# A change to a kernel

A Trainium2 kernel in raw Bass. Each change is traced through the code before it is run; then its result is given, and at the end why.

## The inputs

From the reference program:

~~~python
kernel_name = 'mk_sandwich_d1_jaxref_r8_8c529c'
~~~

The reference program's inputs, by name, type and shape:

~~~text
L0_attn_queries: float32 [8, 512, 128]
L0_attn_keys: float32 [1, 512, 128]
L0_attn_values: float32 [1, 512, 128]
L0_attn_Wq_w: float32 [128, 128]
L0_attn_Wq_b: float32 [128]
L0_attn_Wk_w: float32 [128, 128]
L0_attn_Wk_b: float32 [128]
L0_attn_Wv_w: float32 [128, 128]
L0_attn_Wv_b: float32 [128]
L0_ffn_in_proj_w: float32 [384, 128]
L0_ffn_in_proj_b: float32 [384]
L0_ffn_out_proj_w: float32 [128, 128]
L0_ffn_out_proj_b: float32 [128]
L0_ffn_ln1_g: float32 [128]
L0_ffn_ln1_b: float32 [128]
L0_ffn_ln2_g: float32 [128]
L0_ffn_ln2_b: float32 [128]
L0_ffn_wg: float32 [128, 8]
L0_ffn_w1: float32 [8, 128, 512]
L0_ffn_b1: float32 [8, 512]
L0_ffn_w2: float32 [8, 512, 128]
L0_ffn_b2: float32 [8, 128]
~~~

## The kernel

This version passes the check below. Parts that the changes do not touch are left out, as marked.

~~~python
import math
import numpy as np
P = 128
D = 128
B = 8
S = 512
G = S // P
# ... lines 8 to 13 stand in the diff
QB = 4
NQ = NH * B // QB
TC = S // P
PARTS = 3
PRODUCTS = [(0, 0), (1, 0), (2, 0), (0, 1), (1, 1), (0, 2)]
# ... lines 19 to 24 left out
QPG = 2
# ... lines 26 to 30 left out
        self.engine, self.sem, self.passed, self.base, self.n = engine, sem, passed, 0, 0
    def done(self, ins):
        ins.then_inc(self.sem, 1)
        self.n += 1
        return ins
    def wait(self):
        if isinstance(self.base, int):
            self.engine.wait_ge(self.sem, self.base + self.n)
        else:
            hold(self.engine, self.sem, self.base + self.n, self.passed)
    def enter(self, i, per):
        self.fixed, self.per, self.base, self.n = self.base + self.n, per, i * per + (self.base + self.n), 0
    def leave(self, times):
        assert self.n == self.per, (self.n, self.per)
        self.base, self.n = self.fixed + times * self.per, 0
def build(nc, x, keys, values, wq, bq, wk, bk, wv, bv, win, bin_, wout, bout,
# ... lines 47 to 52 left out
    ADD, SUB, MUL, MAX = ALU.add, ALU.subtract, ALU.mult, ALU.max
    with ExitStack() as ctx:
        def sb(name, shape, dt=F32):
            return ctx.enter_context(nc.sbuf_tensor(name, shape, dt))
        def sem(name):
            return ctx.enter_context(nc.semaphore(name))
        q_dram = nc.dram_tensor("q_parts_dram", (PARTS, P, B * S), BF16, kind="Internal").ap()
        k_dram = nc.dram_tensor("k_rows_dram", (NH, KROWS, S), BF16, kind="Internal").ap()
        a_dram = nc.dram_tensor("attended_dram", (B, NH, DH + 1, S), F32, kind="Internal").ap()
        inv_dram = nc.dram_tensor("inverses_dram", (NH // G, S // D, B, D), F32, kind="Internal").ap()
        ps = ctx.enter_context(nc.psum_tensor("ps", [P, 8, 512], F32))
        X = sb("X", [P, G, B, D])
        XN = sb("XN", [P, G, B, D])
        w_in = sb("w_in", [P, 7, D])
        wT = sb("wT", [P, 7, D])
        bias_col = sb("bias_col", [P, 6])
        bv_row = sb("bv_row", [P, D])
        rows = sb("rows", [P, 5, D])
        wg_sb = sb("wg_sb", [P, E])
        w1T = sb("w1T", [P, 2, FC, D])
# ... lines 73 to 79 stand in the diff
        ident16 = sb("ident16", [P, P], BF16)
        upper = sb("upper", [P, P], BF16)
        all_ones = sb("all_ones", [P, P], BF16)
        same_row = sb("same_row", [P, P])
        first_e = sb("first_e", [P, T * E])
        first_t = sb("first_t", [P, T * E])
        space1, space2, space3 = sb("space1", [P, 4096]), sb("space2", [P, 6144]), sb("space3", [P, 4096])
        space4, space5, space6 = sb("space4", [P, 4096]), sb("space5", [P, 4096]), sb("space6", [P, 4096])
        space7, space8 = sb("space7", [P, 2048]), sb("space8", [P, 2048])
        def view(space, lo, dims, dt=F32, parts=P):
            n = int(np.prod(dims))
            words = n if dt == F32 else n // 2
            v = space[0:parts, lo:lo + words]
            if dt != F32:
                v = v.bitcast(dt)
            names = "abcd"[:len(dims)]
            if len(dims) == 1:
                return v
            return v.rearrange(f"p ({' '.join(names)}) -> p {' '.join(names)}", **dict(zip(names[1:], dims[1:])))
        featT = view(space1, 0, [B, S])
        INV = view(space1, 3072, [B, D])
        YT = view(space1, 0, [G, B, P])
        YT_tiles = view(space1, 0, [G, NT, B, 16])
        q_parts = view(space2, 0, [PARTS, B * S], BF16)
# ... lines 104 to 113 stand in the diff
        v_heads = view(space5, 2048, [TC, NH, 32])
        OT = view(space5, 0, [G, B, P])
        kv_in = view(space6, 0, [2, TC, D])
        kvT = view(space6, 1024, [2, S])
        k_rest = view(space6, 2048, [2, S])
        k_parts = view(space6, 3072, [PARTS, S], BF16)
# ... lines 120 to 128 stand in the diff
        den_sb = sb("den_sb", [P, D])
        st6p = sb("st6p", [P, B, 6])
# ... lines 131 to 139 left out
        st6 = sb("st6", [P, B, 6])
        small = sb("small", [P, 5, B])
        SC = sb("SC", [P, 2 * G, 16, B])
        PC = sb("PC", [P, 2 * G, 16, B])
        mx, sm2 = sb("mx", [P, 2 * G, 16]), sb("sm2", [P, 2 * G, 16])
# ... lines 145 to 163 stand in the diff
        s_ql = [sem(f"stack_loaded{j}") for j in range(4)]
        s_full, s_free = sem("rows_scored"), sem("rows_reduced")
        s_split, s_shift = sem("max_split"), sem("shift_loaded")
        s_sc, s_pr = sem("columns_scored"), sem("probs_ready")
        s_v = sem("v_head_ready")
        s_pv, s_pve = sem("pv_ready"), sem("pv_evacuated")
        s_ast = [sem("attended_stored0"), sem("attended_stored1")]
# ... lines 171 to 179 stand in the diff
        (s_ex, s_ext, s_et, s_av, s_ot) = (sem(n) for n in
            ("probs2_spread", "probs2_turned", "probs2T_copied", "attended2_ready", "attended2_copied"))
        (s_op, s_n3, s_y1, s_lg, s_oh, s_ge, s_cnt, s_gate) = (sem(n) for n in
            ("out_projected", "norm3_done", "y1_ready", "logits_ready", "expert_masks_ready", "gate_exp_done",
             "tokens_counted", "weights_ready"))
        (s_xp, s_we, s_moe, s_n4, s_aff, s_n5, s_y2, s_out) = (sem(n) for n in
# ... lines 186 to 196 stand in the diff
            mean, diff, var, inv = (small[:, j, :] for j in range(4))
            ch.done(dve.tensor_tensor(mean, me, mo, ADD))
            ch.done(dve.tensor_tensor(diff, me, mo, SUB))
            ch.done(dve.tensor_tensor(var, m2e, m2o, ADD))
            ch.wait()
            ch.done(dve.scalar_tensor_tensor(small[:, 4, :], diff, D / 4.0, diff, MUL, MUL))
            ch.done(dve.tensor_scalar(mean, mean, 0.5, None, MUL))
            ch.wait()
            ch.done(dve.tensor_tensor(var, var, small[:, 4, :], ADD))
            ch.wait()
            dve.tensor_scalar(var, var, 1.0 / D, EPS, MUL, ADD).then_inc(s_var, 1)
            dve.wait_ge(s_sd, k + 1)
# ... lines 209 to 216 stand in the diff
            act.activation(small[:, 2, :], small[:, 2, :], ACT.Sqrt).then_inc(s_sd, 1)
        def project_q(act, b):
# ... lines 219 to 232 stand in the diff
            sp.wait_ge(s_out, 16 * G)
        def pool_norm(pool, ch, src, dst):
# ... lines 235 to 266 left out
        def pool_input(pool, ch, g):
# ... lines 268 to 270 left out
            pool.tensor_tensor(XN[:, g], A[:, g], bcast(rows[:, 4, :], B), ADD).then_inc(s_r3, 1)
# ... lines 272 to 274 left out
        def dve_statistics(dve, ready, g, src):
            hold(dve, ready, g + 1, s_passed_dve)
            for b in range(B):
# ... lines 278 to 285 stand in the diff
                if not isinstance(g, int):
                    hold(pool, s_ext, 2 * q - 2, s_passed_pool)
                for h in range(NH2):
                    pool.tensor_tensor(
                        EX[:, half, 4 * h:4 * h + 4, :].rearrange("p t (m n) -> p t m n", n=16),
                        PC[:, q, 4 * h:4 * h + 4, :].rearrange("p t (m o) -> p t m o", o=1).broadcast_to([P, 4, B, 16]),
                        same_row[:].rearrange("p (o m n) -> p o m n", o=1, n=16).broadcast_to([P, 4, B, 16]),
# ... lines 293 to 305 stand in the diff
            with pool.Fori(0, G) as g:
                hold(pool, s_n3, g + 1, s_passed_pool)
# ... lines 308 to 310 left out
                pool.tensor_tensor(A[:, g], A[:, g], bcast(rows[:, 1, :], B), ADD).then_inc(s_y1, 1)
# ... lines 312 to 335 left out
        def back_end_pe(pe):
# ... lines 337 to 340 left out
            def project(g):
# ... lines 342 to 344 left out
                for j, first in ((3, 6), (4, 4)):
                    for half in range(2):
                        mm = pe.matmul(ps[:, first + half, :], wT[:, j, :], same(YT[:, g])[:, half * 512:half * 512 + 512],
                                       start=True, stop=True)
                    mm.then_inc(s_pj, 1)
                pe.wait_ge(s_qkv, 3 * g + 1)
                for t in range(NT):
                    mm = pe.matmul(ps[:, 6 + t // 4, (t % 4) * P:(t % 4 + 1) * P], YT[:, g, t, :],
# ... lines 353 to 386 stand in the diff
                    pe.wait_ge(s_msk, q)
                for t in range(4):
                    for h in range(NH2):
                        rows_h = slice(HD2 * h, HD2 * h + HD2)
                        mm = pe.matmul(ps[:, h, t * P:(t + 1) * P], QF[rows_h, g % 2, 4 * half + t, :],
                                       KF[rows_h, g % 2, 4 * half + t, :], start=True, stop=True)
                mm.then_inc(s_s2, 1)
            pe.wait_ge(s_pve, NQ)
# ... lines 395 to 401 stand in the diff
                if q + 1 < 2 * G:
                    scores2(q + 1)
                for pair in range(2):
# ... lines 405 to 407 left out
                    for k in range(8):
                        mm = pe.transpose(ps[:, 4 + 2 * pair + k // 4, (k % 4) * P:(k % 4 + 1) * P],
# ... lines 410 to 431 left out
            for g in range(G):
                pe.wait_ge(s_yt, 2 * G + 2 * g + 2)
                for b in range(B):
                    col = (g * B + b) * E
                    mm = pe.matmul(ps[:, 0, col:col + E], YT[:, g, b, :], wg_sb[:], start=True, stop=True)
            mm.then_inc(s_lg, 1)
# ... lines 438 to 444 stand in the diff
                    pe.wait_ge(s_gate, 1)
                if t >= 4:
                    pe.wait_ge(s_we, t - 3)
                for half in range(2):
                    pe.matmul(ps[:, bank + half, :], ones_stack[:], c_stack[:, half * 512:half * 512 + 512],
                              start=True, stop=False)
                    mm = pe.matmul(ps[:, bank + half, :], YT[:, t // B, t % B, :],
# ... lines 452 to 454 left out
        def back_end_act(act):
            def project(g):
                act.wait_ge(s_t, g + 1)
                for half in range(2):
                    act.copy(YT_tiles[:, g, :, 4 * half:4 * half + 4, :].rearrange("p t b n -> p b t n"),
                             ps[:, 4 + half, :].rearrange("p (b t n) -> p b t n", b=4, n=16)).then_inc(s_yt, 1)
                for j, dst, first in ((0, QF, 6), (1, KF, 4)):
                    act.wait_ge(s_pj, 3 * g + j + 1)
                    act.activation(same(dst[:, g % 2]), ps[:, first:first + 2, :].rearrange("p a b -> p (a b)"),
                                   ACT.Identity, bias=bias_col[:, 3 + j:4 + j]).then_inc(s_qkv, 1)
                act.wait_ge(s_pj, 3 * g + 3)
# ... lines 466 to 478 stand in the diff
                               ACT.Exp, scale=1.0 / math.sqrt(HD2)).then_inc(s_e2, 1)
            softmax_exp(0)
            for q in range(2 * G):
                g, half = q // QPG, q % QPG
# ... lines 483 to 498 left out
            for g in range(G):
                act.wait_ge(s_t, G + g + 1)
                for half in range(2):
                    act.copy(same(YT[:, g, 4 * half:4 * half + 4]), ps[:, 2 * g + half, :]).then_inc(s_yt, 1)
            act.wait_ge(s_oh, 1)
            act.activation(gexp[:], lsub[:], ACT.Exp).then_inc(s_ge, 1)
# ... lines 505 to 513 stand in the diff
                                  bcast(same_row[:], 16), MUL).then_inc(s_msk, 1)
                hold(dve, s_msk, q + 1, s_passed_dve)
                ch.done(dve.tensor_reduce(SC[:, q], SM[:].rearrange("p a (m n) -> p a m n", n=16), AX.X, ADD))
# ... lines 517 to 521 left out
            def normalise(q):
# ... lines 523 to 527 left out
                dve.tensor_tensor(PC[:, q], PC[:, q], sm2[:, q].rearrange("p (a o) -> p a o", o=1).broadcast_to([P, 16, B]),
                                  MUL).then_inc(s_soft, 1)
# ... lines 530 to 534 left out
            for g in range(G):
# ... lines 536 to 542 stand in the diff
            ch.done(dve.tensor_reduce(lmax[:], L, AX.X, MAX))
            ch.wait()
            ch.done(dve.tensor_tensor(lsub[:].rearrange("p (t e) -> p t e", e=E), L, over_e(lmax), SUB))
# ... lines 546 to 577 left out
            for t in range(T):
# ... lines 579 to 582 left out
                dve.tensor_tensor(SE[:, t % 4], ps[:, bank:bank + 2, :].rearrange("p a (e d) -> p (a e) d", d=D),
                                  weight[:, t * E:(t + 1) * E].rearrange("p (e o) -> p e o", o=1).broadcast_to([P, E, D]),
                                  MUL).then_inc(s_we, 1)
# ... lines 586 to 619 stand in the diff
                r = 0
                for n in (3, 2, 1):
                    src = q_dram[0:n, bass_ds(lo, DH), qs]
                    sp.dma_start(q_stack[r * DH:(r + n) * DH, buf, :], src).then_inc(s_ql[buf], 16)
                    r += n
                src = k_dram[bass_ds(head, 1), :, :].rearrange("o r t -> (o r) t")
                sp.dma_start(k_plain[0:KROWS, buf, :], src).then_inc(s_ql[buf], 16)
                sp.dma_start(k_shift[0:KROWS, buf, :], src).then_inc(s_ql[buf], 16)
# ... lines 628 to 634 left out
            def load_attended(g):
                for par in range(2):
                    sp.wait_ge(s_ast[par], 64 * 4 * (g + 1))
                for h in range(NH // G):
# ... lines 639 to 642 left out
                    sp.dma_start(den_sb[32 * h:32 * h + 32], den.rearrange("b h o (j f) -> (h o j) b f", f=D)).then_inc(s_dl, 16)
# ... lines 644 to 646 left out
            def load_inverses(g):
                sp.wait_ge(s_rs, 16 * (g + 1))
# ... lines 649 to 657 stand in the diff
                kappa = 4 * i + kk
                if not last or kk == 0:
                    if not (isinstance(i, int) and kappa == 0):
# ... lines 661 to 680 left out
            group(G - 1)
# ... lines 682 to 693 stand in the diff
            ch = Chain(pool, s_pc, s_passed_pool)
            ch.done(pool.memset(ident[:], 0.0))
# ... lines 696 to 701 left out
            ch.done(pool.affine_select(out=ident[:], in_=ident[:], compare_op=ALU.not_equal, fill=1.0, base=0,
                                       pattern=[[-1, P]], channel_multiplier=1))
            pool.affine_select(out=upper[:], in_=upper[:], compare_op=ALU.is_ge, fill=0.0, base=0,
# ... lines 705 to 714 stand in the diff
            pool.memset(q_stack, 0.0).then_inc(s_const, 1)
# ... lines 716 to 718 left out
            ch.done(pool.affine_select(out=k_shift[:], in_=k_shift[:], compare_op=ALU.is_gt, fill=-1.0, base=SHIFT_ROW,
                                       pattern=[[0, 4], [0, S]], channel_multiplier=-1))
# ... lines 721 to 724 left out
            def split_max(count, par):
# ... lines 726 to 732 left out
                ch.wait()
# ... lines 734 to 739 stand in the diff
            pool.memset(first_e[:].rearrange("p (t e) -> p t e", e=E)[:, :, 0:1], 0.0).then_inc(s_const, 1)
            pool.memset(first_t[:].rearrange("p (e t) -> p e t", t=T)[:, :, 0:1], 0.0).then_inc(s_const, 1)
            pool.wait_ge(s_vb, TC)
# ... lines 743 to 748 stand in the diff
                if kk % 2 == 0 and not (last and kk == 2):
                    if not (isinstance(i, int) and 4 * i + kk == 0):
                        hold(pool, s_pv, 4 * i + kk, s_passed_pool)
# ... lines 752 to 775 left out
        PV = 7
        @block.tensor
        def _(pe):
# ... lines 779 to 790 stand in the diff
            pe.matmul(ps[:, 4, :], wT[:, 1, :], kvT[:, 0, :], start=True, stop=True).then_inc(s_kp, 1)
            for c in range(TC):
# ... lines 793 to 809 stand in the diff
                for j in range(2):
                    lo = bb * S + (2 * pair + j) * P
                    mm = pe.matmul(ring(n)[:, j, :], q_stack[:, quad_buf, lo:lo + P], k_plain[:, quad_buf, :],
                                   start=True, stop=True)
                mm.then_inc(s_full, 1)
# ... lines 815 to 824 left out
            def multiply_v(par, head_par, tc):
                for bb in range(QB):
                    mm = pe.matmul(ps[32 * bb:32 * bb + 32, PV, :], v_head[:, head_par, tc, :],
                                   probs[:, par, bb, :], start=(tc == 0), stop=(tc == TC - 1))
                if tc == TC - 1:
                    mm.then_inc(s_pv, 1)
            pe.wait_ge(s_ql[0], 80)
            pe.wait_ge(s_qe, B)
            n = 0
            for bb in range(QB):
# ... lines 835 to 840 stand in the diff
                    score_rows(n, 1, bb, pair, n - 1)
                    n += 1
                if bb == 0:
                    turn_max(n, 0, n - 1, 1)
# ... lines 845 to 850 stand in the diff
                n0 = 17 + 9 * kk
# ... lines 852 to 888 left out
        def _(act):
            w_row = [wq, wk, wv]
            for j in range(3):
                act.dma_start(w_in[:, j, :], w_row[j]).then_inc(s_w, 16)
            act.dma_start(kv_in[:, 0], keys.rearrange("o (c p) f -> p (o c) f", p=P)).then_inc(s_kv, 16)
# ... lines 894 to 923 stand in the diff
                    act.activation(probs[:, par, bb, :], ps[:, col_bank((u + bb) % 64), :], ACT.Exp,
# ... lines 925 to 942 left out
            back_end_act(act)
# ... lines 944 to 952 stand in the diff
            ch.done(dve.tensor_tensor(k_rest[:, 1], k_rest[:, 0], k_parts[:, 0], SUB))
            ch.wait()
            ch.done(dve.tensor_copy(k_parts[:, 1], k_rest[:, 1]))
# ... lines 956 to 962 stand in the diff
            dve.wait_ge(s_vset, 2)
# ... lines 964 to 973 stand in the diff
                ch.wait()
# ... lines 975 to 980 stand in the diff
                dve.tensor_reduce(row_max[:, par, c:c + 2], ring(n), AX.X, MAX).then_inc(s_free, 1)
            def copy_turned(n, par, waits):
                dve.wait_ge(s_full, waits)
                src = ps[0:PARTS * QB * TC, 2 * (n % 2), 0:P // 2].bitcast(BF16)
                dve.tensor_copy(max_turned[:, par, :], src).then_inc(s_free, 1)
            n = 0
            for bb in range(QB):
# ... lines 988 to 993 stand in the diff
                    n += 1
# ... lines 995 to 1047 left out
~~~

## The check

Each version is built for the chip and then run in the instruction-level simulator with its race detector on. The run must end, and the outputs must be finite and agree with the reference within bounds. A version can fail by a data race, a semaphore race, a deadlock, NaN or inf, wrong values, a read of memory that it has not written, or a refusal by the build. The simulator fills memory that was never written with NaN and refuses most reads of bytes that still belong to an earlier tile.

## Change 1, to the kernel above

~~~diff
--- before.py
+++ after.py
@@ -8,6 +8,7 @@
 NH, DH = 16, 8
 NH2, HD2 = 4, 32
 E, FF = 8, 512
+E2 = E // 2
 FC = FF // P
 CAP = B * S // E
 T = G * B
@@ -73,7 +74,11 @@
         b1_sb = sb("b1_sb", [E, FF])
         b1T = sb("b1T", [P, FC, E])
         W = sb("W", [P, E, D])
-        c_parts = sb("c_parts", [1, PARTS, E * D], BF16)
+        cT = sb("cT", [P, E])
+        b2_sb = sb("b2_sb", [E, D])
+        c_row = sb("c_row", [E, D])
+        c_rest = sb("c_rest", [E, D])
+        c_parts = sb("c_parts", [E, PARTS, D], BF16)
         c_stack = sb("c_stack", [KPAD, E * D], BF16)
         ones_stack = sb("ones_stack", [KPAD, P], BF16)
         ident = sb("ident", [P, P])
@@ -104,10 +109,10 @@
         QF, KF, VT = (view(space2, k * 2 * B * P, [2, NT, P]) for k in range(3))
         SE = view(space2, 0, [4, E, D])
         q_stack = view(space3, 0, [4, QB * S], BF16, KPAD)
-        w1_sb = view(space3, 0, [E, FF])
         EX = view(space3, 0, [QPG, 16, P])
+        w1_sb = view(space4, 0, [E2, FF])
+        w2_sb = view(space4, E2 * FF, [E2, FC, D])
         probs = view(space4, 0, [2, QB, S])
-        w2_sb = view(space4, 0, [E, FC, D])
         ET = view(space4, 0, [QPG, 16, P])
         qf = view(space5, 0, [2, S])
         rest = view(space5, 1024, [2, S])
@@ -120,9 +125,6 @@
         A = view(space6, 0, [G, B, D])
         k_plain = view(space7, 0, [4, S], BF16, KPAD)
         k_shift = view(space7, 1024, [4, S], BF16, KPAD)
-        b2_sb = view(space7, 0, [E * D], F32, 1)
-        c_row = view(space7, 1024, [E * D], F32, 1)
-        c_rest = b2_sb
         SM = view(space8, 0, [16, P])
         lsub, gexp, eq, cum, place = (view(space8, k * T * E, [T * E]) for k in range(5))
         tot, incl = (view(space8, k * T * E, [E, B, G]) for k in (5, 6))
@@ -145,19 +147,20 @@
         lmax, gate = sb("lmax", [P, T]), sb("gate", [P, T])
         weight = sb("weight", [P, T * E])
         mask1 = sb("mask1", [P, T * E], BF16)
-        s_x = [sem(f"x_loaded{g}") for g in range(G)]
-        s_kv, s_w, s_b, s_w1, s_w2, s_bc = sem("kv_loaded"), sem("w_loaded"), sem("b_loaded"), sem("w1_loaded"), sem("w2_loaded"), sem("rows_loaded")
-        s_b2 = sem("b2_loaded")
+        s_x = [sem(f"x_loaded{u}") for u in range(4)]
+        s_kv, s_w, s_b, s_w1, s_w2, s_bc = (sem(n) for n in
+            ("kv_loaded", "w_loaded", "b_loaded", "w1_loaded", "w2_loaded", "bv_row_loaded"))
+        s_b1, s_b2, s_rows = sem("b1_loaded"), sem("b2_loaded"), sem("rows_loaded")
         s_passed_pool, s_passed_dve, s_passed_pe = sem("passed_pool"), sem("passed_dve"), sem("passed_pe")
         s_const = sem("constants_set")
-        s_pc, s_dc, s_ac = sem("pool_chain"), sem("dve_chain"), sem("act_chain")
+        s_pc, s_dc = sem("pool_chain"), sem("dve_chain")
         s_wt, s_wtc = sem("w_turned"), sem("wT_copied")
         s_kvt, s_kvtc = sem("kv_turned"), sem("kvT_copied")
         s_kp, s_kpe = sem("k_projected"), sem("k_evacuated")
         s_vp, s_vpe = sem("v_projected"), sem("v_evacuated")
         s_ks, s_kst = sem("k_split"), sem("k_stored")
         s_xn, s_xt, s_xtc = sem("x_normed"), sem("x_turned"), sem("xT_copied")
-        s_qp, s_qe, s_qs, s_qst = sem("q_projected"), sem("q_evacuated"), sem("q_split"), sem("q_stored")
+        s_qp, s_qe, s_qs, s_qst = sem("q_projected"), sem("q_evacuated"), sem("q_split"), [sem("q_stored0"), sem("q_stored1")]
         s_var, s_sd = sem("variance_ready"), sem("deviation_ready")
         s_vb = sem("v_biased")
         s_vset = sem("v_heads_set")
@@ -171,9 +174,10 @@
         (s_al, s_dl, s_rc, s_rs, s_rb, s_r1, s_st, s_r2, s_n2, s_r3) = (sem(n) for n in
             ("attended_loaded", "denominators_loaded", "inverses_ready", "inverses_stored", "inverses_loaded",
              "residual1_added", "statistics_ready", "residual2_added", "encoder_input_ready", "out_bias_added"))
-        (s_b1t, s_b1c, s_w1t, s_w1c, s_W, s_Wc) = (sem(n) for n in
+        (s_b1t, s_b1c, s_w1t, s_w1c, s_wu, s_Wc) = (sem(n) for n in
             ("b1_turned", "b1T_copied", "w1_turned", "w1T_copied", "w12_multiplied", "W_copied"))
-        (s_csum, s_csplit, s_cl) = (sem(n) for n in ("c_row_ready", "c_split", "c_loaded"))
+        (s_cT, s_ct, s_csum, s_csplit, s_cl) = (sem(n) for n in
+            ("cT_copied", "c_turned", "c_row_ready", "c_split", "c_loaded"))
         (s_t, s_yt, s_pj, s_qkv) = (sem(n) for n in ("tokens_turned", "tokensT_copied", "qkv_projected", "qkv_copied"))
         (s_s2, s_msk, s_sub, s_e2, s_soft) = (sem(n) for n in
             ("scores2_ready", "scores2_masked", "scores2_less_max", "exp2_done", "softmax2_done"))
@@ -186,11 +190,12 @@
             ("experts_done", "experts_weighed", "experts_summed", "norm4_done", "affine2_done", "norm5_done",
              "output_ready", "output_stored"))
         same = lambda t: t.rearrange("p a b -> p (a b)")
+        UNITS = [[(g, b) for g in gs for b in bs] for bs in (range(0, QB), range(QB, B)) for gs in (range(0, 2), range(2, 4))]
         x_tok = x.rearrange("b (g p) f -> g p b f", p=P)
         out_tok = out.rearrange("b (g p) f -> g p b f", p=P)
         def norm(dve, ch, k, src, dst):
             for b in range(B):
-                ins = dve.bn_stats(st6[:, b, :], src[:, b, :])
+                ins = dve.bn_stats(st6[:, b, :], src(b))
             ch.done(ins)
             ch.wait()
             me, m2e, mo, m2o = (st6[:, :, j] for j in (1, 2, 4, 5))
@@ -209,8 +214,10 @@
             ch.done(dve.reciprocal(inv, var))
             ch.wait()
             for b in range(B):
-                ins = dve.tensor_scalar(dst[:, b, :], src[:, b, :], small[:, 0, b:b + 1], small[:, 3, b:b + 1], SUB, MUL)
+                ins = dve.tensor_scalar(dst(b), src(b), small[:, 0, b:b + 1], small[:, 3, b:b + 1], SUB, MUL)
             return ins
+        def tiles(t, g):
+            return lambda b: t[:, g, b, :]
         NORM = 8
         def root(act, k):
             act.wait_ge(s_var, k + 1)
@@ -219,14 +226,60 @@
             act.wait_ge(s_qp, b + 1)
             if b >= 2:
                 act.wait_ge(s_qs, b - 1)
-            act.activation(qf[:, b % 2], ps[:, b, :], ACT.Relu, bias=bias_col[:, 0:1]).then_inc(s_ac, 1)
-            act.activation(q_parts[:, 0, b * S:(b + 1) * S], ps[:, b, :], ACT.Relu,
+            act.activation(qf[:, b % 2], ps[:, b % QB, :], ACT.Relu, bias=bias_col[:, 0:1])
+            act.activation(q_parts[:, 0, b * S:(b + 1) * S], ps[:, b % QB, :], ACT.Relu,
                            bias=bias_col[:, 0:1]).then_inc(s_qe, 1)
+        W1T_BANK, W_BANK, C_BANK = 6, 5, 4
+        def turn_b1(pe):
+            for c in range(FC):
+                mm = pe.transpose(ps[:, C_BANK, c * E:(c + 1) * E], b1_sb[:, c * P:(c + 1) * P], ident[0:E, 0:E])
+            mm.then_inc(s_b1t, 1)
+        def fold_weights(pe, r):
+            pe.wait_ge(s_w1, 16 * (r + 1))
+            pe.wait_ge(s_w2, 16 * (r + 1))
+            def turn_w1(e):
+                if e >= 2:
+                    pe.wait_ge(s_w1c, e - 1)
+                for c in range(FC):
+                    mm = pe.transpose(ps[:, W1T_BANK + e % 2, c * P:(c + 1) * P],
+                                      w1_sb[:, e % E2, c * P:(c + 1) * P], ident[:])
+                mm.then_inc(s_w1t, 1)
+            turn_w1(E2 * r)
+            pe.wait_ge(s_b1c, 1)
+            if r:
+                pe.wait_ge(s_Wc, r)
+            for j in range(E2):
+                e = E2 * r + j
+                if j + 1 < E2:
+                    turn_w1(e + 1)
+                for c in range(FC):
+                    pe.matmul(ps[:, C_BANK, 64 + e:64 + e + 1], w2_sb[:, j, c, :], b1T[:, c, e:e + 1],
+                              start=(c == 0), stop=(c == FC - 1))
+                pe.wait_ge(s_w1c, e + 1)
+                for c in range(FC):
+                    mm = pe.matmul(ps[:, W_BANK, j * D:(j + 1) * D], w1T[:, e % 2, c, :], w2_sb[:, j, c, :],
+                                   start=(c == 0), stop=(c == FC - 1))
+                mm.then_inc(s_wu, 1)
+        def turn_c(pe):
+            pe.wait_ge(s_cT, 1)
+            pe.transpose(ps[0:E, C_BANK, 128:128 + P], cT[:], ident[:]).then_inc(s_ct, 1)
+        def copy_weights(act, r):
+            if r == 0:
+                act.wait_ge(s_b1t, 1)
+                act.copy(b1T[:].rearrange("p c e -> p (c e)"), ps[:, C_BANK, 0:FC * E]).then_inc(s_b1c, 1)
+            for e in range(E2 * r, E2 * r + E2):
+                act.wait_ge(s_w1t, e + 1)
+                if e >= 2:
+                    act.wait_ge(s_wu, e - 1)
+                act.copy(w1T[:, e % 2], ps[:, W1T_BANK + e % 2, :]).then_inc(s_w1c, 1)
+        def copy_folded(act, r):
+            act.wait_ge(s_wu, E2 * (r + 1))
+            act.copy(W[:, E2 * r:E2 * r + E2].rearrange("p e d -> p (e d)"), ps[:, W_BANK, :]).then_inc(s_Wc, 1)
+            if r == 1:
+                act.copy(cT[:], ps[:, C_BANK, 64:64 + E]).then_inc(s_cT, 1)
         def bcast(row, k):
             return row.rearrange("p (o f) -> p o f", o=1).broadcast_to([P, k, D])
         def back_end_sp(sp):
-            sp.wait_ge(s_csplit, 1)
-            sp.dma_start(c_stack[0:PARTS, :], c_parts[0:1, :, :]).then_inc(s_cl, 16)
             for g in range(G):
                 sp.wait_ge(s_y2, g + 1)
                 sp.dma_start(out_tok[g], A[:, g]).then_inc(s_out, 16)
@@ -278,8 +331,6 @@
                 ins = dve.bn_stats(st6p[:, b, :], src[:, g, b, :])
             ins.then_inc(s_st, 1)
         def back_end_pool(pool, ch):
-            pool.wait_ge(s_W, 1)
-            pool.wait_ge(s_csum, 1)
             def spread(g, half):
                 q = QPG * g + half
                 hold(pool, s_soft, q + 1, s_passed_pool)
@@ -293,13 +344,6 @@
                         MUL).then_inc(s_ex, 1)
             for half in range(QPG):
                 spread(0, half)
-            ch.done(pool.tensor_copy(c_parts[:, 0], c_row))
-            ch.wait()
-            ch.done(pool.tensor_tensor(c_rest, c_row, c_parts[:, 0], SUB))
-            ch.wait()
-            ch.done(pool.tensor_copy(c_parts[:, 1], c_rest))
-            ch.wait()
-            pool.tensor_tensor(c_parts[:, 2], c_rest, c_parts[:, 1], SUB).then_inc(s_csplit, 1)
             with pool.Fori(1, G) as g:
                 for half in range(QPG):
                     spread(g, half)
@@ -353,34 +397,6 @@
                                    wT[:, 5, :], start=True, stop=True)
                 mm.then_inc(s_pj, 1)
                 pe.wait_ge(s_qkv, 3 * g + 3)
-            def weights():
-                for c in range(FC):
-                    mm = pe.transpose(ps[:, 6, c * E:(c + 1) * E], b1_sb[:, c * P:(c + 1) * P], ident[0:E, 0:E])
-                mm.then_inc(s_b1t, 1)
-                pe.wait_ge(s_w1, 16)
-                pe.wait_ge(s_w2, 16)
-                def turn_w1(e):
-                    if e >= 2:
-                        pe.wait_ge(s_w1c, e - 1)
-                    for c in range(FC):
-                        mm = pe.transpose(ps[:, e % 2, c * P:(c + 1) * P], w1_sb[:, e, c * P:(c + 1) * P], ident[:])
-                    mm.then_inc(s_w1t, 1)
-                turn_w1(0)
-                pe.wait_ge(s_b1c, 1)
-                for e in range(E):
-                    if e + 1 < E:
-                        turn_w1(e + 1)
-                    pe.wait_ge(s_w1c, e + 1)
-                    lo = (e % 4) * D
-                    for c in range(FC):
-                        pe.matmul(ps[:, 2 + e // 4, lo:lo + D], w1T[:, e % 2, c, :], w2_sb[:, e, c, :],
-                                  start=(c == 0), stop=(c == FC - 1))
-                    for c in range(FC):
-                        mm = pe.matmul(ps[0:1, 4 + e // 4, lo:lo + D], b1T[:, c, e:e + 1], w2_sb[:, e, c, :],
-                                       start=(c == 0), stop=(c == FC - 1))
-                mm.then_inc(s_W, 1)
-                pe.wait_ge(s_Wc, 1)
-                pe.wait_ge(s_csum, 1)
             def scores2(q):
                 g, half = q // QPG, q % QPG
                 if q >= 1:
@@ -395,7 +411,6 @@
             pe.wait_ge(s_pr, NQ * 16)
             project(0)
             project(1)
-            weights()
             scores2(0)
             for q in range(2 * G):
                 g, half = q // QPG, q % QPG
@@ -438,7 +453,7 @@
             pe.wait_ge(s_oh, 1)
             pe.matmul(ps[:, 1, 0:T * E], upper[:], mask1[:], start=True, stop=True)
             pe.matmul(ps[:, 2, 0:T * E], all_ones[:], mask1[:], start=True, stop=True).then_inc(s_cnt, 1)
-            pe.wait_ge(s_cl, 16)
+            pe.wait_ge(s_cl, 16 * PARTS)
             for t in range(T):
                 bank = 2 * ((t + 2) % 4)
                 if t == 2:
@@ -466,13 +481,6 @@
                 act.copy(same(VT[:, g % 2]), ps[:, 6:8, :].rearrange("p a b -> p (a b)")).then_inc(s_qkv, 1)
             project(0)
             project(1)
-            act.wait_ge(s_b1t, 1)
-            act.copy(b1T[:].rearrange("p c e -> p (c e)"), ps[:, 6, 0:FC * E]).then_inc(s_b1c, 1)
-            for e in range(E):
-                act.wait_ge(s_w1t, e + 1)
-                act.copy(w1T[:, e % 2], ps[:, e % 2, :]).then_inc(s_w1c, 1)
-            act.wait_ge(s_W, 1)
-            act.copy(W[:].rearrange("p e d -> p (e d)"), ps[:, 2:4, :].rearrange("p a b -> p (a b)")).then_inc(s_Wc, 1)
             def softmax_exp(q):
                 act.wait_ge(s_sub, q + 1)
                 act.activation(PC[:, q].rearrange("p a b -> p (a b)"), SC[:, q].rearrange("p a b -> p (a b)"),
@@ -505,9 +513,6 @@
             with act.Fori(2 * G, 4 * G) as k:
                 root(act, k)
         def back_end_dve(dve, ch):
-            dve.wait_ge(s_W, 1)
-            dve.wait_ge(s_b2, 16)
-            dve.tensor_tensor(c_row, ps[0:1, 4:6, :].rearrange("p a b -> p (a b)"), b2_sb, ADD).then_inc(s_csum, 1)
             def compact(q):
                 hold(dve, s_s2, q + 1, s_passed_dve)
                 dve.tensor_tensor(SM[:], ps[:, 0:4, :].rearrange("p a (t f) -> p (a t) f", f=P),
@@ -536,7 +541,7 @@
                 dve.wait_ge(s_op, g + 1)
                 ch.done(dve.tensor_tensor(same(A[:, g]), ps[:, 2 * g:2 * g + 2, :].rearrange("p a b -> p (a b)"), same(XN[:, g]), ADD))
                 ch.wait()
-                norm(dve, ch, g + 1 * G, A[:, g], A[:, g]).then_inc(s_n3, 1)
+                norm(dve, ch, g + 1 * G, tiles(A, g), tiles(A, g)).then_inc(s_n3, 1)
             dve.wait_ge(s_lg, 1)
             L = ps[:, 0, 0:T * E].rearrange("p (t e) -> p t e", e=E)
             over_e = lambda v: v[:].rearrange("p (t o) -> p t o", o=1).broadcast_to([P, T, E])
@@ -586,34 +591,42 @@
             with dve.Fori(0, G) as g:
                 ch.enter(g, NORM)
                 dve.wait_ge(s_moe, B * g + B)
-                norm(dve, ch, g + 2 * G, A[:, g], A[:, g]).then_inc(s_n4, 1)
+                norm(dve, ch, g + 2 * G, tiles(A, g), tiles(A, g)).then_inc(s_n4, 1)
             ch.leave(G)
             with dve.Fori(0, G) as g:
                 ch.enter(g, NORM)
                 dve.wait_ge(s_aff, g + 1)
-                norm(dve, ch, g + 3 * G, A[:, g], A[:, g]).then_inc(s_n5, 1)
+                norm(dve, ch, g + 3 * G, tiles(A, g), tiles(A, g)).then_inc(s_n5, 1)
             ch.leave(G)
         block = ctx.enter_context(nc.Block())
         @block.sync
         def _(sp):
-            for g in range(G):
-                sp.dma_start(X[:, g], x_tok[g]).then_inc(s_x[g], 16)
-            sp.dma_start(bias_col[:, 0:1], bq.rearrange("(p o) -> p o", o=1)).then_inc(s_b, 16)
-            sp.dma_start(bias_col[:, 1:2], bk.rearrange("(p o) -> p o", o=1)).then_inc(s_b, 16)
-            sp.dma_start(bias_col[:, 2:3], bv.rearrange("(p o) -> p o", o=1)).then_inc(s_b, 16)
+            for u, unit in enumerate(UNITS):
+                for g, b in (unit[0], unit[QB]):
+                    sp.dma_start(X[:, g, b:b + QB], x_tok[g][:, b:b + QB]).then_inc(s_x[u], 16)
+            for j, row in enumerate((bq, bk, bv)):
+                sp.dma_start(bias_col[:, j:j + 1], row.rearrange("(p o) -> p o", o=1)).then_inc(s_b, 16)
+            sp.dma_start(bv_row[:], bv.rearrange("(o f) -> o f", o=1).broadcast_to([P, D])).then_inc(s_bc, 16)
+            def load_weights(r):
+                es = slice(E2 * r, E2 * r + E2)
+                sp.dma_start(w1_sb, w1[es].rearrange("e p f -> p e f")).then_inc(s_w1, 16)
+                sp.dma_start(w2_sb, w2[es].rearrange("e (c p) d -> p e c d", p=P)).then_inc(s_w2, 16)
+            sp.dma_start(b1_sb[:], b1).then_inc(s_b1, 16)
+            load_weights(0)
             for j in range(3):
                 sp.dma_start(bias_col[:, 3 + j:4 + j], bin_[j * P:(j + 1) * P].rearrange("(p o) -> p o", o=1)).then_inc(s_b, 16)
             sp.wait_ge(s_ks, 1)
             for r, (_, part) in enumerate(PRODUCTS):
                 sp.dma_start(k_dram[:, r * DH:(r + 1) * DH, :].rearrange("h d t -> h d t"),
                              k_parts[:, part, :]).then_inc(s_kst, 16)
-            for half in range(2):
+            sp.dma_start(b2_sb[:], b2).then_inc(s_b2, 16)
+            for j, r in enumerate((ln1g, ln1b, ln2g, ln2b, bout)):
+                sp.dma_start(rows[:, j, :], r.rearrange("(o f) -> o f", o=1).broadcast_to([P, D])).then_inc(s_rows, 16)
+            sp.dma_start(wg_sb[:], wg).then_inc(s_rows, 16)
+            def store_q(half):
                 sp.wait_ge(s_qs, QB * (half + 1))
                 cols = slice(half * QB * S, (half + 1) * QB * S)
-                sp.dma_start(q_dram[:, :, cols].rearrange("r p s -> p r s"), q_parts[:, :, cols]).then_inc(s_qst, 16)
-            sp.wait_ge(s_kst, 16 * len(PRODUCTS))
-            sp.wait_ge(s_qst, 32)
-            sp.wait_ge(s_qp, B)
+                sp.dma_start(q_dram[:, :, cols].rearrange("r p s -> p r s"), q_parts[:, :, cols]).then_inc(s_qst[half], 16)
             def load_stack(head, half, buf):
                 lo = head * DH
                 qs = slice(half * QB * S, (half + 1) * QB * S)
@@ -649,9 +662,21 @@
                 for h in range(NH // G):
                     src = inv_dram[h:h + 1].rearrange("o j b f -> o j (b f)").broadcast_to([DH, S // D, B * D])
                     sp.dma_start(same(INV[32 * h:32 * h + 32]), src).then_inc(s_rb, 16)
+            store_q(0)
+            sp.wait_ge(s_kst, 16 * len(PRODUCTS))
             sp.wait_ge(s_const, 8)
-            for kappa in range(3):
-                load_stack(kappa // 2, kappa % 2, kappa)
+            sp.wait_ge(s_qst[0], 16)
+            load_stack(0, 0, 0)
+            load_stack(1, 0, 2)
+            store_q(1)
+            sp.wait_ge(s_wu, E2)
+            load_weights(1)
+            sp.wait_ge(s_qst[1], 16)
+            load_stack(0, 1, 1)
+            sp.wait_ge(s_csplit, 1)
+            for r in range(PARTS):
+                sp.dma_start(c_stack[r:r + 1, :].rearrange("o (e d) -> o e d", d=D),
+                             c_parts[:, r:r + 1, :].rearrange("e o d -> e (o d)")).then_inc(s_cl, 16)
             sp.wait_ge(s_free, 8 + 3)
             load_shift(0, 0)
             def slot(i, kk, last):
@@ -682,12 +707,8 @@
             sp.wait_ge(s_pve, NQ)
             store_attended(NH - 1, 1, 1)
             load_attended(G - 1)
-            sp.dma_start(w1_sb, w1.rearrange("e p f -> p e f")).then_inc(s_w1, 16)
             store_inverses(G - 1)
             load_inverses(G - 1)
-            sp.wait_ge(s_pv, NQ)
-            sp.dma_start(w2_sb, w2.rearrange("e (c p) d -> p e c d", p=P)).then_inc(s_w2, 16)
-            sp.dma_start(b2_sb, b2.rearrange("(o e) d -> o (e d)", o=1)).then_inc(s_b2, 16)
             back_end_sp(sp)
         @block.gpsimd
         def _(pool):
@@ -705,10 +726,6 @@
                                pattern=[[1, P]], channel_multiplier=-1).then_inc(s_const, 1)
             ch.wait()
             pool.tensor_copy(ident16[:], ident[:]).then_inc(s_const, 1)
-            for m in range(-7, 8):
-                ch.done(pool.affine_select(out=same_row[:], in_=same_row[:], compare_op=ALU.not_equal, fill=1.0,
-                                           base=16 * m, pattern=[[-1, P]], channel_multiplier=1))
-                ch.wait()
             pool.memset(v_heads[:], 0.0).then_inc(s_vset, 1)
             pool.wait_ge(s_vset, 1)
             pool.memset(v_heads[:, :, :, DH:DH + 1], 1.0).then_inc(s_vset, 1)
@@ -734,6 +751,10 @@
                 pool.tensor_tensor(parts[:, 2], r, parts[:, 1], SUB).then_inc(s_split, 1)
             def pick_v(head, par):
                 pool.tensor_copy(v_head[:, par], v_heads[:, :, head, :]).then_inc(s_v, 1)
+            for m in range(-7, 8):
+                ch.done(pool.affine_select(out=same_row[:], in_=same_row[:], compare_op=ALU.not_equal, fill=1.0,
+                                           base=16 * m, pattern=[[-1, P]], channel_multiplier=1))
+                ch.wait()
             ch.done(pool.memset(first_e[:], 1.0))
             ch.done(pool.memset(first_t[:], 1.0))
             ch.wait()
@@ -743,6 +764,14 @@
             pool.wait_ge(s_vset, 2)
             pick_v(0, 0)
             split_max(8, 0)
+            pool.wait_ge(s_csum, 1)
+            ch.done(pool.tensor_copy(c_parts[:, 0], c_row[:]))
+            ch.wait()
+            ch.done(pool.tensor_tensor(c_rest[:], c_row[:], c_parts[:, 0], SUB))
+            ch.wait()
+            ch.done(pool.tensor_copy(c_parts[:, 1], c_rest[:]))
+            ch.wait()
+            pool.tensor_tensor(c_parts[:, 2], c_rest[:], c_parts[:, 1], SUB).then_inc(s_csplit, 1)
             def slot(i, kk, last):
                 if not last or kk < 3:
                     split_max(36 * i + 9 * (kk + 1) + 8, (kk + 1) % 2)
@@ -779,12 +808,12 @@
             pe.wait_ge(s_const, 4)
             pe.wait_ge(s_w, 16 * 5)
             for j in range(7):
-                mm = pe.transpose(ps[:, j // 4, (j % 4) * P:(j % 4 + 1) * P], w_in[:, j, :], ident[:])
+                mm = pe.transpose(ps[:, 4 + j // 4, (j % 4) * P:(j % 4 + 1) * P], w_in[:, j, :], ident[:])
             mm.then_inc(s_wt, 1)
             pe.wait_ge(s_kv, 32)
             for a in range(2):
                 for c in range(TC):
-                    mm = pe.transpose(ps[:, 2 + a, c * P:(c + 1) * P], kv_in[:, a, c, :], ident[:])
+                    mm = pe.transpose(ps[:, 6 + a, c * P:(c + 1) * P], kv_in[:, a, c, :], ident[:])
             mm.then_inc(s_kvt, 1)
             pe.wait_ge(s_wtc, 1)
             pe.wait_ge(s_kvtc, 1)
@@ -793,17 +822,27 @@
                 mm = pe.matmul(ps[:, 5, c * P:(c + 1) * P], kvT[:, 1, c * P:(c + 1) * P], wT[:, 2, :],
                                start=True, stop=True)
             mm.then_inc(s_vp, 1)
-            for g in range(G):
-                pe.wait_ge(s_xn, g + 1)
-                if g == 0:
-                    pe.wait_ge(s_kpe, 1)
-                    pe.wait_ge(s_vpe, 1)
-                for b in range(B):
-                    mm = pe.transpose(ps[:, b, g * P:(g + 1) * P], XN[:, g, b, :], ident[:])
+            def turn_unit(u):
+                pe.wait_ge(s_xn, u + 1)
+                for g, b in UNITS[u]:
+                    mm = pe.transpose(ps[:, b % QB, g * P:(g + 1) * P], XN[:, g, b, :], ident[:])
                 mm.then_inc(s_xt, 1)
-            for b in range(B):
-                pe.wait_ge(s_xtc, b + 1)
-                pe.matmul(ps[:, b, :], wT[:, 0, :], featT[:, b, :], start=True, stop=True).then_inc(s_qp, 1)
+            def project_half(half):
+                for b in range(QB * half, QB * half + QB):
+                    pe.wait_ge(s_xtc, b + 1)
+                    pe.matmul(ps[:, b % QB, :], wT[:, 0, :], featT[:, b, :], start=True, stop=True).then_inc(s_qp, 1)
+            turn_unit(0)
+            turn_unit(1)
+            project_half(0)
+            pe.wait_ge(s_kpe, 1)
+            pe.wait_ge(s_vpe, 1)
+            pe.wait_ge(s_b1, 16)
+            turn_b1(pe)
+            fold_weights(pe, 0)
+            pe.wait_ge(s_qe, QB)
+            turn_unit(2)
+            turn_unit(3)
+            project_half(1)
             def score_rows(n, quad_buf, bb, pair, waits):
                 if waits is not None:
                     pe.wait_ge(s_free, waits)
@@ -835,6 +874,8 @@
                 for pair in range(2):
                     score_rows(n, 0, bb, pair, n - 1 if n >= 2 else None)
                     n += 1
+            fold_weights(pe, 1)
+            turn_c(pe)
             pe.wait_ge(s_ql[1], 80)
             for bb in range(QB):
                 for pair in range(2):
@@ -845,6 +886,8 @@
                     n += 1
             assert n == 17
             pe.wait_ge(s_shift, 16)
+            pe.wait_ge(s_Wc, 2)
+            pe.wait_ge(s_csum, 1)
             for bb in range(QB):
                 score_columns(bb, 0, 0, bb, None if bb < 3 else 1)
             def slot(i, kk, last):
@@ -894,30 +937,32 @@
             act.dma_start(kv_in[:, 1], values.rearrange("o (c p) f -> p (o c) f", p=P)).then_inc(s_kv, 16)
             act.dma_start(w_in[:, 3:6, :], win.rearrange("(j p) f -> p j f", p=P)).then_inc(s_w, 16)
             act.dma_start(w_in[:, 6, :], wout).then_inc(s_w, 16)
-            act.dma_start(bv_row[:], bv.rearrange("(o f) -> o f", o=1).broadcast_to([P, D])).then_inc(s_bc, 16)
-            for j, r in enumerate((ln1g, ln1b, ln2g, ln2b, bout)):
-                act.dma_start(rows[:, j, :], r.rearrange("(o f) -> o f", o=1).broadcast_to([P, D])).then_inc(s_bc, 16)
-            act.dma_start(wg_sb[:], wg).then_inc(s_bc, 16)
-            act.dma_start(b1_sb[:], b1).then_inc(s_bc, 16)
             root(act, 0)
-            root(act, 1)
             act.wait_ge(s_wt, 1)
             act.copy(wT[:].rearrange("p j f -> p (j f)"),
-                     ps[:, 0:2, :].rearrange("p a b -> p (a b)")[:, 0:7 * P]).then_inc(s_wtc, 1)
+                     ps[:, 4:6, :].rearrange("p a b -> p (a b)")[:, 0:7 * P]).then_inc(s_wtc, 1)
             act.wait_ge(s_kvt, 1)
-            act.copy(kvT, ps[:, 2:4, :]).then_inc(s_kvtc, 1)
-            act.wait_ge(s_b, 96)
+            act.copy(kvT, ps[:, 6:8, :]).then_inc(s_kvtc, 1)
+            root(act, 1)
+            act.wait_ge(s_b, 16 * 3)
             act.wait_ge(s_kp, 1)
             act.activation(k_rest[:, 0], ps[:, 4, :], ACT.Relu, bias=bias_col[:, 1:2]).then_inc(s_kpe, 1)
+            def project_half(half):
+                act.wait_ge(s_xt, 2 * (half + 1))
+                for b in range(QB * half, QB * half + QB):
+                    act.copy(featT[:, b], ps[:, b % QB, :]).then_inc(s_xtc, 1)
+                    if b % QB:
+                        project_q(act, b - 1)
+                project_q(act, QB * half + QB - 1)
+            project_half(0)
+            copy_weights(act, 0)
             root(act, 2)
+            copy_folded(act, 0)
             root(act, 3)
-            for b in range(B):
-                if b == 0:
-                    act.wait_ge(s_xt, G)
-                act.copy(featT[:, b], ps[:, b, :]).then_inc(s_xtc, 1)
-                if b >= 1:
-                    project_q(act, b - 1)
-            project_q(act, B - 1)
+            project_half(1)
+            copy_weights(act, 1)
+            copy_folded(act, 1)
+            act.wait_ge(s_b, 16 * 6)
             def exps(par, tc, u, waits):
                 for bb in range(QB):
                     act.wait_ge(s_sc, waits + bb + 1)
@@ -944,9 +989,12 @@
         @block.vector
         def _(dve):
             ch = Chain(dve, s_dc, s_passed_dve)
-            for g in range(2):
-                dve.wait_ge(s_x[g], 16)
-                norm(dve, ch, g, X[:, g], XN[:, g]).then_inc(s_xn, 1)
+            def norm_unit(u):
+                dve.wait_ge(s_x[u], 32)
+                at = lambda t: lambda j: t[:, UNITS[u][j][0], UNITS[u][j][1], :]
+                norm(dve, ch, u, at(X), at(XN)).then_inc(s_xn, 1)
+            norm_unit(0)
+            norm_unit(1)
             dve.wait_ge(s_kpe, 1)
             ch.done(dve.tensor_copy(k_parts[:, 0], k_rest[:, 0]))
             ch.wait()
@@ -956,7 +1004,7 @@
             ch.wait()
             dve.tensor_tensor(k_parts[:, 2], k_rest[:, 1], k_parts[:, 1], SUB).then_inc(s_ks, 1)
             dve.wait_ge(s_vp, 1)
-            dve.wait_ge(s_bc, 16 * 8)
+            dve.wait_ge(s_bc, 16)
             dve.tensor_tensor(v_tmp[:], ps[:, 5, :].rearrange("p (c f) -> p c f", c=TC),
                               bv_row[:].rearrange("p (o f) -> p o f", o=1).broadcast_to([P, TC, D]), ADD).then_inc(s_vpe, 1)
             dve.wait_ge(s_vpe, 1)
@@ -964,10 +1012,7 @@
             for c in range(TC):
                 dve.tensor_scalar(v_heads[:, c, :, 0:DH], v_tmp[:, c, :].rearrange("p (h d) -> p h d", d=DH),
                                   0.0, None, MAX).then_inc(s_vb, 1)
-            for g in range(2, G):
-                dve.wait_ge(s_x[g], 16)
-                norm(dve, ch, g, X[:, g], XN[:, g]).then_inc(s_xn, 1)
-            for b in range(B):
+            def split_q(b):
                 cols = slice(b * S, (b + 1) * S)
                 dve.wait_ge(s_qe, b + 1)
                 ch.done(dve.tensor_tensor(rest[:, b % 2], qf[:, b % 2], q_parts[:, 0, cols], SUB))
@@ -975,6 +1020,12 @@
                 ch.done(dve.tensor_copy(q_parts[:, 1, cols], rest[:, b % 2]))
                 ch.wait()
                 dve.tensor_tensor(q_parts[:, 2, cols], rest[:, b % 2], q_parts[:, 1, cols], SUB).then_inc(s_qs, 1)
+            norm_unit(2)
+            for b in range(QB):
+                split_q(b)
+            norm_unit(3)
+            for b in range(QB, B):
+                split_q(b)
             def reduce_rows(n, par, bb, pair, waits):
                 dve.wait_ge(s_full, waits)
                 c = bb * TC + 2 * pair
@@ -988,6 +1039,9 @@
                 for pair in range(2):
                     reduce_rows(n, 0, bb, pair, n + 1)
                     n += 1
+            dve.wait_ge(s_ct, 1)
+            dve.wait_ge(s_b2, 16)
+            dve.tensor_tensor(c_row[:], ps[0:E, C_BANK, 128:128 + P], b2_sb[:], ADD).then_inc(s_csum, 1)
             for bb in range(QB):
                 for pair in range(2):
                     reduce_rows(n, 1, bb, pair, n + 1)
~~~

### Trace

1. The diff, hunk by hunk:
- Constants: E2 = 4.
- Buffers: cT, b2_sb, c_row and c_rest get tensors of their own, and c_parts changes shape. w1_sb and w2_sb become half size, both in space4. The space7 views of b2 and c are gone.
- Semaphores: s_x is per unit, s_qst becomes a pair, s_b1, s_rows, s_wu, s_cT and s_ct are new, and s_ac and s_W go.
- UNITS, and norm with callables.
- project_q uses bank b % 4. The fold_weights, turn_c, copy_weights and copy_folded helpers use banks 4 to 7.
- Back end: the weights block, the c split and the c sum are removed there. s_cl is awaited at 48.
- SP: loads are reordered, with two load_weights rounds, store_q(0/1), and c_stack loaded row by row.
- Pool: same_row is built later, and the c split follows split_max(8, 0).
- PE: w and kv turn in banks 4 to 7, then units, half projections and folds.
- ACT: fewer loads, roots interleaved with project_half, s_b awaited at 48 and later at 96.
- DVE: norm_unit and split_q are interleaved, and the c sum comes after eight row reductions.

2. Space. c_parts falls from 3·1024·2 = 6144 bytes per partition to 3·128·2 = 768. The additions are 32 + 3·512 = 1568 bytes. The total shrinks. In space4, w1_sb takes words 0..2047 and w2_sb takes 2048 + 4·4·128 = 4096, exactly the end. That closes.

3. Units. UNITS[0] is g 0,1 with b 0..3; UNITS[1] is g 2,3 with b 0..3; units 2 and 3 repeat this for b 4..7. Elements [0] and [QB] give the two g values, so each unit gets two DMAs on its own s_x[u], and `dve.wait_ge(s_x[u], 32)` is the full count. Unit 0 turns into banks 0..3, columns 0..255, and unit 1 into columns 256..511. Coverage is complete.

4. Early PSUM. wT comes from banks 4,5 and kvT from 6,7. PE waits for s_wtc and s_kvtc before it writes banks 4 and 5 again. turn_b1 writes bank 4 after `pe.wait_ge(s_kpe, 1)`, and bank 5 is reused after s_vpe. That closes.

5. Bias loads. SP issues bq, bk and bv, each `.then_inc(s_b, 16)`. With no wait between, it issues bv_row, b1, w1 and w2 on other semaphores, then the three bin_ columns, again `.then_inc(s_b, 16)`. The first SP wait, `sp.wait_ge(s_ks, 1)`, comes after all of them. ACT now does `act.wait_ge(s_b, 16 * 3)` and then reads bias_col[:, 1:2]. Is 48 reachable only by the first three? Six DMAs, worth 96 in all, can be in flight together. The Trainium skill on DMA says that completion is not FIFO per issuing engine, and that a shared semaphore's count can be filled by a later DMA's engine completions before the earlier data lands. Nothing before this wait orders the bin_ increments: the s_ks wait depends on ACT having passed it. So different increments can meet 48. The old wait was 96, the full total, and did not have this property. This is a semaphore race, and the read of bias_col rests on it.

6. Does the order around it save it? ACT reaches the wait after root 0, s_wt, s_kvt and root 1. Those depend on s_x, s_w and s_kv, none of them tied to bq, bk or bv. Nothing closes the suspicion.

7. ACT against DVE in the first half. ACT runs root(0), root(1), the k evacuation and project_half(0). With b = 0 it copies; b = 1 runs project_q(0); b = 2 runs project_q(1); b = 3 runs project_q(2), which holds `act.wait_ge(s_qs, b - 1)`, that is s_qs ≥ 1. s_qs is incremented only at the end of split_q. DVE runs norm_unit(0), norm_unit(1), the k split, the v work and then `norm_unit(2)` before split_q(0). norm with k = 2 waits `dve.wait_ge(s_sd, k + 1)`, so s_sd ≥ 3. s_sd rises only in root, and `root(act, 2)` stands after project_half(0) and copy_weights(act, 0).

8. Can another party break that ring? PE only supplies s_xt and s_qp, and the third s_sd increment is ACT's own. ACT waits for split_q(0), which waits for norm_unit(2), which waits for root(2) behind the blocked ACT instruction. It is a hang on every schedule once ACT gets there. It lies later in ACT's program than the wait of step 5.

9. Weight folding. Round 0 reads w1_sb and w2_sb after s_w1 and s_w2 reach 16. load_weights(1) follows `sp.wait_ge(s_wu, E2)`, whose last increment is on the matmul after all round 0 reads, since matmuls complete in program order. Round 1 waits for 32, and its DMAs are issued after the earlier counts were met, so no in-flight mixing arises. In bank 4, the c columns 64..71 are closed groups of one column each, and b1T columns 0..31 are copied before `pe.wait_ge(s_b1c, 1)` releases PE. probs overwrites space4 only after score_columns, which stands behind `pe.wait_ge(s_Wc, 2)`. That closes.

10. The c path. cT [128, 8] turns into ps[0:8, 4, 128:256], and DVE adds b2_sb [8, 128] after s_ct and s_b2. Pool touches only SBUF and waits for s_csum. c_parts goes out as three DMAs, each 8·128 elements into one row of 1024. Element counts agree, and the s_cl total of 48 is awaited whole. PE waits for s_csum before score_columns. That closes.

11. Stack loads. store_q(0) uses s_qst[0] and store_q(1) uses s_qst[1], each awaited at its full 16. Buffers 0, 2 and 1 have separate s_ql semaphores. No further partial count appears here.

12. Weighing. Two faults stand: the partial count on s_b with all six increments unordered, and the ring through s_qs and s_sd. The ring is certain, but ACT must first pass the s_b wait, and a detector that judges order rather than luck meets that wait before anything stalls. A build refusal is not suggested by any printed operand. The forecast is a semaphore race at `act.wait_ge(s_b, 16 * 3)`, with the deadlock at project_q(2) behind it and next most likely to be the report.

Verdict before the run: it fails with a semaphore race (chance of passing: 2 in 100).

### Result

The version failed with a semaphore race.

~~~text
SemaphoreRace: Activation (I-4195) waits for semaphore $106 b_loaded >= 48, which can be met by SP (I-60) (incremented it to 16), SP (I-61) (incremented it to 32), SP (I-62) (incremented it to 48) and also by SP (I-67) (incremented it to 64), SP (I-68) (incremented it to 80), SP (I-69) (incremented it to 96): on hardware the wait may pass after either.
~~~

## Trying a fix

Step 5 found it: the b_loaded wait for 48 can mix I-60 to I-62 with I-67 to I-69. The `bin_` loads need their own semaphore. Step 7's ring needs four splits before `norm_unit(2)`; no changed line awaits `s_rows`, so Pool and PE get that wait.

~~~diff
--- before.py
+++ after.py
@@ -152,4 +152,5 @@
             ("kv_loaded", "w_loaded", "b_loaded", "w1_loaded", "w2_loaded", "bv_row_loaded"))
         s_b1, s_b2, s_rows = sem("b1_loaded"), sem("b2_loaded"), sem("rows_loaded")
+        s_bin = sem("bin_loaded")
         s_passed_pool, s_passed_dve, s_passed_pe = sem("passed_pool"), sem("passed_dve"), sem("passed_pe")
         s_const = sem("constants_set")
@@ -615,5 +616,5 @@
             load_weights(0)
             for j in range(3):
-                sp.dma_start(bias_col[:, 3 + j:4 + j], bin_[j * P:(j + 1) * P].rearrange("(p o) -> p o", o=1)).then_inc(s_b, 16)
+                sp.dma_start(bias_col[:, 3 + j:4 + j], bin_[j * P:(j + 1) * P].rearrange("(p o) -> p o", o=1)).then_inc(s_bin, 16)
             sp.wait_ge(s_ks, 1)
             for r, (_, part) in enumerate(PRODUCTS):
@@ -766,4 +767,5 @@
             split_max(8, 0)
             pool.wait_ge(s_csum, 1)
+            pool.wait_ge(s_rows, 16 * 6)
             ch.done(pool.tensor_copy(c_parts[:, 0], c_row[:]))
             ch.wait()
@@ -888,4 +890,5 @@
             pe.wait_ge(s_shift, 16)
             pe.wait_ge(s_Wc, 2)
+            pe.wait_ge(s_rows, 16 * 6)
             pe.wait_ge(s_csum, 1)
             for bb in range(QB):
@@ -963,5 +966,5 @@
             copy_weights(act, 1)
             copy_folded(act, 1)
-            act.wait_ge(s_b, 16 * 6)
+            act.wait_ge(s_bin, 16 * 3)
             def exps(par, tc, u, waits):
                 for bb in range(QB):
@@ -1021,7 +1024,7 @@
                 ch.wait()
                 dve.tensor_tensor(q_parts[:, 2, cols], rest[:, b % 2], q_parts[:, 1, cols], SUB).then_inc(s_qs, 1)
-            norm_unit(2)
             for b in range(QB):
                 split_q(b)
+            norm_unit(2)
             norm_unit(3)
             for b in range(QB, B):
~~~

Each bias group is now awaited at its whole count of 48, and `s_rows` at 96 for its six loads. The first four splits need only ACT's first half, and `root(act, 2)` then follows on both sides, so the ring is open. SP issues the rows without needing Pool or PE. The risk is a left-out wait on `s_b` for 96, or a hazard in left-out back-end lines that relied on the removed weights block. Passing is more likely than not. Chance of passing: 66 in 100.

The patched version passed the check.

The pass confirms that the patched version has no race the check finds and that it ends. No run tested the ring hunk or the `s_rows` waits alone, and the patched version was not run on a chip. The patch cures the race. "needs four splits" is false: `project_q(3)` asks `s_qs` for 2. Moving all four gives up `norm_unit(2)` ahead of them; by the code, moving `root(act, 2)` ahead of `project_half(0)` would also do. "SP issues the rows without needing Pool or PE" is false too: SP first waits for `s_ks`, which rests on PE's `s_kp` and, through PE's wait on `s_const`, on Pool. That work stands ahead of the new `s_rows` waits, so they close no ring.

## Why change 1 failed

The Trainium skill's DMA page gives the deciding rule: a count shared by DMAs in flight can be filled by a later one before an earlier one has landed, since completion is not FIFO per issuing engine. Before the change `act.wait_ge(s_b, 96)` asked for the full total, which only all six loads can meet. On a chip ACT could read stale bias bytes, so a chip would be harmed too.

The trace in hindsight. The forecast was right, and step 5 decided it, with step 6 excluding other ordering. Step 1 listed `s_rows` as new, but no later step followed it to the readers of `rows` and `wg_sb`. Change 1 adds no wait on that name, and the left-out lines are unchanged, so they cannot hold one. The result settles the doubt about which fault is met first. The ring of steps 7 and 8 follows from the printed code, but no run shows it: the patched version opens it in the same run that cures the race.

To carry over. When a full-count wait on a semaphore shared by several DMAs is lowered to a partial count, check whether later DMAs on it can already be in flight. When loads move to a new semaphore, check that every reader is ordered after a wait on it, its own or another engine's.
